# A change to a kernel

A Trainium2 kernel in raw Bass. Each change is traced through the code before it is run; then its result is given, and at the end why.

## The inputs

From the reference program:

~~~python
kernel_name = 'mk_cond_resid_d4_seqx_r4_27de65'
~~~

The reference program's inputs, by name, type and shape:

~~~text
x: float32 [8, 256, 1024]
condB_codebook: float32 [8]
itok_B_0_7: int32 [8]
itok_B_0_23: int32 [8]
itok_B_0_15: int32 [8]
L0_cond_weight: float32 [1024, 1024]
L0_cond_scale_log: float32 [1024, 8, 1]
L0_cond_lora_A: float32 [64, 1024]
L0_cond_lora_B: float32 [1024, 64]
L1_cond_W: float32 [1024, 1024]
L1_cond_Wr: float32 [8, 1024]
L1_cond_A: float32 [8, 16, 1024]
L1_cond_B: float32 [8, 1024, 16]
L2_cond_W: float32 [1024, 1024]
L2_cond_b: float32 [1024]
L2_cond_lora_As: float32 [32, 1024, 16]
L2_cond_lora_Bs: float32 [32, 16, 1024]
L3_cond_weight: float32 [16, 1024, 1024]
~~~

## The kernel

This version passes the check below. Parts that the changes do not touch are left out, as marked.

~~~python
from contextlib import ExitStack
import concourse.bass as bass
from concourse import mybir
F32 = mybir.dt.float32
F32R = mybir.dt.float32r
I32 = mybir.dt.int32
ALU = mybir.AluOpType
ACT = mybir.ActivationFunctionType
AX_X = mybir.AxisListType.X
P = 128
D = 1024
KT = D // P
NB = 8
# ... lines 14 to 17 left out
R1 = 16
ER = NE * R1
R0 = 64
R2 = 16
NL = 8
U0 = D
A0 = U0 + NB * R2
EC = A0 + ER + NE
EW = EC + R2
TW = ER + NE + R2
SLOT = [7 if i == 1 else 3 + i // 2 if i % 2 else i // 2 for i in range(NB)]
TILE_AT = [A0, A0 - R2]
A_AT, WR_AT, NOW_AT = [0, R2], [ER, R2 + ER], [ER + NE, 0]
LEFT = [(0, 384), (384, 512), (896, 256)]
RIGHT = [(0, 384), (384, 512), (896, 392)]
assert sum(LEFT[2]) == A0 and sum(RIGHT[2]) == EC
# ... lines 34 to 40 stand in the diff
ROUNDS = LEVELS + 5
CHUNKS = ([(0, m, c) for c in range(3) for m in range(2)] + [(0, m, c) for m in range(2, KT) for c in range(3)]
          + [(1, m, c) for m in range(KT) for c in ((2, 0, 1) if m == KT - 1 else (0, 1, 2))])
N1 = 3 * KT
TILE_DONE = [max(n for n, (s, m, _) in enumerate(CHUNKS) if (s, m) == divmod(i, KT)) + 1 for i in range(2 * KT)]
# ... lines 46 to 55 stand in the diff
    beats = iter([("beat", p, r) for p in range(PAIRS) for r in range(ROUNDS)])
    def some(n):
# ... lines 58 to 70 stand in the diff
        plan += [("w1", m + 1) if m + 1 < KT else ("w0", 0)]
        done = [("f", n) for n in range(3 * m - 3, 3 * m)]
        for n, beat in enumerate(some(ROUNDS_IN[m])):
            plan += done[n:n + 1] + [beat]
        plan += done[ROUNDS_IN[m]:]
    for c in range(3):
        plan += [("e1", c, kk) for kk in range(3)] + [("f", chunk_number(0, KT - 1, c)), ("e1", c, 3)]
    plan += [("w0", 1)] + some(ROUNDS_IN[KT])
    for m in range(1, KT):
        if m + 1 < KT:
            plan += [("w0", m + 1)]
        plan += [("f", N1 + 3 * m - 3 + i) for i in range(3)] + some(ROUNDS_IN.get(KT + m, 0))
        if m == 4:
            plan += [("lbias",)]
        if m == 6:
            plan += [("x", i) for i in range(4)]
    for c in (2, 0, 1):
        plan += [("e2", c, kk) for kk in range(3)] + [("f", chunk_number(1, KT - 1, c)), ("e2", c, 3)]
        plan += [("banks", chunk_number(1, KT - 1, c))]
    return plan
def build(nc, x, cb, lang, id2, id3, w0, scale_log, lora_a, lora_bt, w1, wrt, at, bcat,
          w2t, b, las, lbs, w3t, y):
    plan = phase1_plan()
    with ExitStack() as ctx:
        def sb(name, shape, dt):
            return ctx.enter_context(nc.sbuf_tensor(name, shape, dt))
        def sem(name):
            return ctx.enter_context(nc.semaphore(name))
        with ExitStack() as whole:
            def place(name, shape):
                return whole.enter_context(nc.sbuf_tensor(name, shape, F32))
            e_lo_w = place("e_both_w", [P, 2, KT, EW])[:, 1, :, :]
            mid_w = place("e_mid_w", [P, KT * EC + R2 * 2])
            w0_w = place("w0_w", [P, KT, D])
            ring_lo_w = place("ring_lo_w", [P, 4, 512])
            xraw = place("xraw", [P, 2, D])
        e_both = sb("e_both", [P, 2, KT, EW], F32R)
        mid = sb("e_mid", [P, KT * EC + R2 * 2], F32R)
        x_both = sb("x_both", [P, KT, D], F32R)
        ring_lo = sb("ring_lo", [P, 4, 512], F32R)
        x_pair = sb("x_pair", [P, 2, D], F32R)
        ring_hi = sb("ring_hi", [P, 4, 512], F32R)
        raw = sb("raw", [P, RAW, D], F32)
        tmp = sb("tmp", [P, 4, 512], F32)
        bc_hi = sb("bc_hi", [P, D], F32R)
        bc_lo = sb("bc_lo", [P, D], F32R)
# ... lines 117 to 120 left out
        ident = sb("ident", [P, P], F32)
# ... lines 122 to 126 left out
        thr = sb("thr", [P, NL], F32)
# ... lines 128 to 133 left out
        ids_sb = sb("ids_sb", [1, 2, NB], I32)
# ... lines 135 to 138 left out
        ps = ctx.enter_context(nc.psum_tensor("ps", [P, 8, 512], F32))
# ... lines 140 to 150 left out
        h2_tok = scales[:, :, :, :].rearrange("p a k e -> p (a k e)").rearrange("p (t c) -> p t c", t=4)
        gt_hi, gt_lo = bc_hi[:, 0:TG], bc_lo[:, 0:TG]
        bs_half = [bc_hi[0:96, TG:D], bc_lo[0:96, TG:D]]
        stack_b, stack_a, stack_al = bc_hi, bc_lo, x_pair[:, 1, :]
        acc = [tmp[:, 2 * i:2 * i + 2, :].rearrange("p a c -> p (a c)") for i in range(2)]
        def ring(of, i):
            return of[:, 2 * (i % 2):2 * (i % 2) + 2, :].rearrange("p a (c t) -> p (a c) t", t=P)
        def delta_of(p):
            return raw[:, 2 * (p % 2):2 * (p % 2) + 2, :].rearrange("p a (c t) -> p (a c) t", t=2 * P)
        bcat_up = e_mid[:, 7, 0:D].rearrange("p (k t) -> p k t", t=P)
        bcat_down = e_mid[:, 6, 0:D].rearrange("p (k t) -> p k t", t=P)
        bcat_raw = e_mid_w[:, 6, 0:D].rearrange("p (k t) -> p k t", t=P)
        def w1_raw(m):
            return w0_w[:, 6 + m % 2, :].rearrange("p (k t) -> p k t", t=P)
        def w0_raw(m):
            return w0_w[:, m, :].rearrange("p (k t) -> p k t", t=P)
# ... lines 167 to 174 stand in the diff
        s_w2 = [sem(f"s_w2_{i}") for i in range(9)]
        s_as = sem("s_as")
        s_a = sem("s_a")
        s_w1 = [sem(f"s_w1_{i}") for i in range(2)]
        s_w0 = [sem(f"s_w0_{m}") for m in range(KT)]
        s_w1_first = sem("s_w1_first")
        first_up = sem("first_up")
# ... lines 182 to 189 stand in the diff
        bcat_hi = sem("bcat_hi")
        bcat_lo = sem("bcat_lo")
        w2_diag = sem("w2_diag")
        w2_hi = sem("w2_hi")
        w2_lo = sem("w2_lo")
        as_hi = sem("as_hi")
        as_lo = sem("as_lo")
        a_hi = sem("a_hi")
        a_lo = sem("a_lo")
        ring_diag = sem("ring_diag")
        ring_up = sem("ring_up")
        ring_down = sem("ring_down")
        br_mm = sem("br_mm")
        br_up = sem("br_up")
        br_down = sem("br_down")
# ... lines 205 to 215 left out
        s_ident = sem("s_ident")
# ... lines 217 to 236 left out
        gt_done = sem("gt_done")
        part_done = sem("part_done")
        tok_done = sem("tok_done")
        h2_clear = sem("h2_clear")
        h2_tok_done = sem("h2_tok_done")
        h2t_mm = sem("h2t_mm")
        h2_hi_done = sem("h2_hi_done")
        h2_done = sem("h2_done")
        x3_mm = sem("x3_mm")
        x3_hi_done = sem("x3_hi_done")
        x3_done = sem("x3_done")
        y_mm = sem("y_mm")
        y_free = sem("y_free")
        y_even = sem("y_even")
        y_odd = sem("y_odd")
# ... lines 252 to 257 stand in the diff
        def w2_piece(c, kk):
            c0, w = LEFT[c]
            return slice(2 * kk, KT if c == 2 else 2 * kk + 2), slice(c0, min(c0 + w, D))
        def w2_diagonals(c, kk):
            return [k for k in range(KT) if CHUNK_OF[k] == c and (c == 2 or k // 2 == kk) and k != DVE_DIAG]
        def w2_diag_count(c, kk):
            order = [(i, j) for i in range(3) for j in W2_ORDER[i]]
            return sum(len(w2_diagonals(*piece)) for piece in order[:order.index((c, kk)) + 1])
        def step_of(p, r, i):
            return 2 * (ROUNDS * p + r) + i + 1
        def add_of(p, level, i):
            return 2 * ((LEVELS - 1) * p + level - 1) + i + 1
        def load_w2(queue, c, kk):
            ks, cols = w2_piece(c, kk)
# ... lines 272 to 277 stand in the diff
                if m >= 2:
                    sp.wait_ge(ring_down, m - 1)
                sp.dma_start(w1_raw(m), w1[:, m * P:(m + 1) * P].rearrange("(k p) c -> p k c", p=P)
                             ).then_inc(s_w1[m % 2], 16)
# ... lines 282 to 287 stand in the diff
            for kk in W2_ORDER[0][2:]:
                load_w2(sp, 0, kk)
            sp.dma_start(bcat_raw, bcat.rearrange("p (k t) -> p k t", t=P)).then_inc(s_bcat, 16)
# ... lines 291 to 303 stand in the diff
            for i in range(NB):
                a = sp.value_load(ids_sb[0:1, 0, i:i + 1], min_val=0, max_val=las.shape[0] - 1)
                sp.dma_start(as_raw[:, SLOT[i] * P:(SLOT[i] + 1) * P],
                             las[bass.ds(a, 1)].rearrange("a p c -> p (a c)")).then_inc(s_as, 16)
            load_w1(2)
            sp.dma_start(a_raw, at.rearrange("p (k t) -> p k t", t=P)).then_inc(s_a, 16)
            load_w0(2)
            load_w0(3)
            sp.dma_start(wr_raw[:, :, :], wrt).then_inc(s_a, 16)
            sp.dma_start(lang_i[:, :], lang.rearrange("(o n) -> o n", o=1).to_broadcast([P, NB])
                         ).then_inc(s_small, 16)
            sp.dma_start(bias_col[:, :], b).then_inc(s_small, 16)
            for m in range(3, KT):
                load_w1(m)
                if m == 3:
                    sp.wait_ge(as_lo, 1)
                    load_w0(4)
                if m == 4:
                    sp.wait_ge(a_lo, 2)
                    load_w0(5)
            for m in (6, 7):
                sp.wait_ge(ring_down, m + 1)
                load_w0(m)
            def load_x(g, i):
                sp.wait_ge(x_lo_done, 4 * g + i + 1)
                sp.dma_start(xraw[:, i % 2, :], x[bass.ds(g, 1), :, i * D:(i + 1) * D]
                             .rearrange("g p c -> p (g c)")).then_inc(s_x[i % 2], 16)
            def load_w3(g, j, k):
                slot = k % RAW
                a = sp.value_load(ids_sb[0:1, 1, bass.ds(2 * g + j, 1)], min_val=0,
                                  max_val=w3t.shape[0] - 1)
                sp.wait_ge(w3_lo, 2 * (16 * g + 8 * j + k + 1))
                sp.dma_start(raw[:, slot, :], w3t[bass.ds(a, 1), k * P:(k + 1) * P, :]
                             .rearrange("a p c -> p (a c)")).then_inc(s_w3[slot], 16)
            def load_bs(g):
                for j in range(2):
                    a = sp.value_load(ids_sb[0:1, 0, bass.ds(2 * g + j, 1)], min_val=0,
                                      max_val=lbs.shape[0] - 1)
                    sp.wait_ge(bs_done, 2 * (g + 1))
                    for c in range(3):
                        sp.dma_start(bs_raw[32 * c + R2 * j:32 * c + R2 * (j + 1), :],
# ... lines 345 to 357 left out
                        load_x(g + 1, 2 + k // 2)
            for i in range(4):
                load_x(0, i)
            with sp.Fori(0, G - 1) as g:
                group(g, False)
            group(G - 1, True)
            for i in (1, 3):
                h, t = divmod(i, 2)
                sp.wait_ge(y_odd, h + 1)
                sp.dma_start(y[4 * G - 2 + t:4 * G - 1 + t, :, h * 512:(h + 1) * 512]
                             .rearrange("t p c -> p (t c)"), tmp[:, i, :]).then_inc(y_out[i], 16)
        @block.gpsimd
        def _(pool):
            pool.memset(ident[:, :], 0.0).then_inc(s_ident, 1)
            pool.iota(iota_i[:, :], pattern=[[1, NE]], base=0, channel_multiplier=0).then_inc(s_iota, 1)
            pool.wait_ge(s_ident, 1)
            pool.affine_select(out=ident[:, :], in_=ident[:, :], compare_op=ALU.not_equal, fill=1.0, base=0,
                               pattern=[[-1, P]], channel_multiplier=1).then_inc(s_ident, 1)
# ... lines 376 to 381 stand in the diff
                if item[0] == "w2":
                    _, c, kk = item
                    for k in w2_diagonals(c, kk):
                        pool.wait_ge(s_w2[4 * c + kk], 16)
                        add_identity(e_lo_w[:, k, k * P:(k + 1) * P]).then_inc(w2_diag, 1)
                elif item[0] == "w1" and item[1] > 0:
# ... lines 388 to 397 stand in the diff
                    add_identity(w0_raw(m)[:, m, :]).then_inc(ring_diag, 1)
            def now(g, first):
                pool.wait_ge(h2t_mm, g)
                for j in range(2):
                    if j == 0:
                        cols, to = bass.ds(U0 + R2 * g, R2), EC
                    else:
                        cols, to = slice(A0 - R2, A0) if first else bass.ds(U0 + 3 * R2 + R2 * g, R2), A0 - R2
                    if j == 1 and first:
                        pool.sem_inc(now_ready, 1)
                    else:
                        pool.tensor_copy(e_both[:, :, :, to:to + R2], e_both[:, :, :, cols]).then_inc(now_ready, 1)
                    own = slice(R2 * j, R2 * (j + 1))
                    pool.tensor_copy(br_now_hi[:, j, own], br_hi[:, cols]).then_inc(now_ready, 1)
                    pool.tensor_copy(br_now_lo[:, j, own], br_lo[:, cols]).then_inc(now_ready, 1)
            def w3_identity(g, j, k):
                slot = k % RAW
                d = raw[:, slot, k * P:(k + 1) * P]
                pool.wait_ge(s_w3[slot], 16 * (4 * g + 2 * j + k // RAW + 1))
                pool.tensor_tensor(d, d, ident[:, :], ALU.add).then_inc(w3_diag, 1)
            def group(g, last):
                for j in range(2):
                    for k in range(KT):
                        w3_identity(g, j, k)
                        if j == 0 and k == 5 and not last:
                            now(g + 1, False)
            pool.wait_ge(br_down, 3)
            pool.wait_ge(e2_down, 4)
            now(0, True)
            pool.wait_ge(q_dve, step_of(PAIRS - 1, ROUNDS - 1, 1))
            pool.memset(h2_tok[:, :, :], 0.0).then_inc(h2_clear, 1)
            with pool.Fori(0, G - 1) as g:
                group(g, False)
# ... lines 431 to 446 stand in the diff
                act.wait_ge(s_w2[4 * c + kk], 16)
                if w2_diagonals(c, kk):
                    act.wait_ge(w2_diag, w2_diag_count(c, kk))
                if (c, kk) == (0, DVE_DIAG // 2):
                    act.wait_ge(w2_diag_dve, 1)
                act.activation(e_hi[:, ks, cols], e_lo_w[:, ks, cols], ACT.Copy).then_inc(w2_hi, 1)
            def split_ring(i, whole):
                if i == 0:
                    act.wait_ge(first_diag, 1)
                else:
                    act.wait_ge(ring_diag, i)
                if i >= 2:
                    act.wait_ge(chunk_mm, TILE_DONE[i - 2])
                ks = slice(0, KT if i else 4)
                act.activation(ring(ring_hi, i)[:, ks, :], whole[:, ks, :], ACT.Copy).then_inc(ring_up, 1)
# ... lines 462 to 467 left out
                                       bias=dif[:, LEVELS - 1 - level:LEVELS - level]).then_inc(q_add, 1)
            def evac(n):
                step, m, c = CHUNKS[n]
                c0, w = (LEFT, RIGHT)[step][c]
                act.wait_ge(chunk_mm, n + 1)
                act.activation((e_mid_w, e_lo_w)[step][:, m, c0:c0 + w], ps[:, CHUNK_BANK[n], 0:w],
                               ACT.Copy).then_inc(chunk_out, 1)
            def split_x(g, i):
                act.wait_ge(s_x[i % 2], 16 * (2 * g + i // 2 + 1))
                act.activation(x_hi[:, 2 * i:2 * i + 2, :], xraw[:, i % 2, :].rearrange("p (c t) -> p c t", c=2),
                               ACT.Copy).then_inc(x_hi_done, 1)
            for item in plan:
                what = item[0]
                if what == "delta":
                    delta(item[1])
# ... lines 483 to 493 stand in the diff
                    split_ring(item[1], w1_raw(item[1]))
                elif what == "w0":
                    split_ring(KT + item[1], w0_raw(item[1]))
                elif what == "br":
                    c0, w = LEFT[item[1]]
                    act.wait_ge(br_mm, item[1] + 1)
                    act.activation(br_hi[:, c0:c0 + w], ps[:, BR_BANK[item[1]], 0:w], ACT.Copy).then_inc(br_up, 1)
                elif what == "thr":
                    act.wait_ge(s_scale, 32)
                    act.activation(scl[:, :, :], scl[:, :, :], ACT.Exp).then_inc(s_exp, 1)
                elif what == "as":
                    act.wait_ge(s_as, 16 * NB)
                    act.activation(e_hi[:, :, U0:A0].rearrange("p k (b r) -> p k b r", b=NB),
                                   as_raw.rearrange("p (b k r) -> p k b r", b=NB, k=KT), ACT.Copy).then_inc(as_hi, 1)
                elif what == "a":
                    act.wait_ge(s_a, 32)
                    act.activation(e_hi[:, :, A0:A0 + ER], a_raw, ACT.Copy).then_inc(a_hi, 1)
                    act.activation(e_hi[:, :, A0 + ER:EC], wr_raw[:, :, :], ACT.Copy).then_inc(a_hi, 1)
                elif what == "beat":
                    if item[1:] == (0, 3):
                        act.wait_ge(s_set, SET_END)
                    beat(*item[1:])
                elif what == "f":
                    evac(item[1])
                elif what == "e1":
                    _, c, kk = item
                    c0, w = RIGHT[c]
                    ks, cols = slice(2 * kk, 2 * kk + 2), slice(c0, min(c0 + w, A0))
                    act.wait_ge(chunk_mm, chunk_number(0, KT - 1, c) + 1)
                    act.wait_ge(chunk_out, chunk_number(0, KT - 1, c) + 1 if kk == 3 else TILE_DONE[KT - 2])
                    act.activation(e_hi[:, ks, cols], e_mid_w[:, ks, cols], ACT.Copy).then_inc(e1_up, 1)
                elif what == "e2":
                    _, c, kk = item
                    c0, w = RIGHT[c]
                    ks, cols = slice(2 * kk, 2 * kk + 2), slice(c0, c0 + w)
                    act.wait_ge(chunk_mm, chunk_number(1, KT - 1, c) + 1)
                    act.wait_ge(chunk_out, chunk_number(1, KT - 1, c) + 1 if kk == 3 else TILE_DONE[2 * KT - 2])
                    act.activation(e_hi[:, ks, cols], e_lo_w[:, ks, cols], ACT.Copy).then_inc(e2_up, 1)
                elif what == "x":
                    act.wait_ge(ring_down, 2 * KT)
                    split_x(0, item[1])
                elif what == "banks":
                    act.wait_ge(chunk_out, item[1] + 1)
                    act.sem_inc(y_free, {0: 5, 1: 1, 2: 2}[CHUNK_BANK[item[1]]])
                    if CHUNK_BANK[item[1]] == 2:
                        act.sem_inc(y_mm, 4)
            def split_w3(g, j, k):
                act.wait_ge(w3_diag, 16 * g + 8 * j + k + 1)
                for h in range(2):
# ... lines 543 to 550 left out
                    act.activation(ring_hi[:, (2 * k + h) % 4, :], raw[:, k % RAW, h * 512:(h + 1) * 512],
                                   ACT.Copy).then_inc(w3_hi, 1)
            def y_evac(g, j, i):
# ... lines 554 to 557 left out
                act.activation(tmp[:, i, :], ps[:, Y_BANKS[j][2 * t + h], :], ACT.Copy).then_inc(y_free, 1)
# ... lines 559 to 561 left out
            def y_last(i):
# ... lines 563 to 565 left out
                act.activation(tmp[:, i, :], ps[:, Y_BANKS[1][2 * t + h], :], ACT.Copy).then_inc(y_even, 1)
# ... lines 567 to 569 left out
            def group(g, last):
# ... lines 571 to 573 left out
                act.activation(tok, ps[:, 4:8, TW:2 * TW], ACT.Copy).then_inc(part_done, 1)
                act.wait_ge(tok_done, g + 1)
                act.wait_ge(h2_clear, 1)
                for j in range(2):
                    act.activation(h2_tok[:, 2 * j:2 * j + 2, R2 * j:R2 * (j + 1)],
                                   tok[:, 2 * j:2 * j + 2, NOW_AT[j]:NOW_AT[j] + R2], ACT.Copy).then_inc(h2_tok_done, 1)
# ... lines 580 to 582 left out
                for h in range(2):
                    act.activation(bs_half[h], bs_raw[:, h * 512:(h + 1) * 512], ACT.Copy).then_inc(bs_hi1, 1)
                act.wait_ge(gt_mm, g + 1)
                act.activation(gt_hi, ps[:, 7, :], ACT.Copy).then_inc(gt_hi_done, 1)
                act.wait_ge(h2t_mm, g + 1)
                act.activation(h2_k[0:32, :], ps[0:32, 5, :], ACT.Copy, scale=2.0).then_inc(h2_hi_done, 1)
                act.activation(h2_k[32:64, :], ps[0:32, 5, :], ACT.Copy, scale=2.0).then_inc(h2_hi_done, 1)
                for m in range(KT):
                    act.wait_ge(x3_mm, KT * g + m + 1)
                    act.activation(x3_hi[:, m, :], ps[:, m % 5, :], ACT.Identity,
# ... lines 593 to 619 left out
        def _(dve):
# ... lines 621 to 625 left out
            def minus(out, whole, hi):
                return dve.tensor_tensor(out, whole, hi.bitcast(F32), ALU.subtract)
            def thresholds():
# ... lines 629 to 639 left out
                def s(i):
                    return thr[:, i:i + 1]
# ... lines 642 to 659 left out
                dve.wait_ge(s_bias, 2)
                dve.tensor_tensor(lbias[:, :, :], iota_f[:, :].unsqueeze(1).to_broadcast([P, NB, NE]),
                                  lang_f[:, :].unsqueeze(2).to_broadcast([P, NB, NE]), ALU.is_equal).then_inc(s_bias, 1)
                dve.wait_ge(s_bias, 3)
                dve.tensor_scalar(lbias[:, :, :], lbias[:, :, :], 5.0, None, ALU.mult).then_inc(s_bias, 1)
            def split_ring(i, whole):
                dve.wait_ge(ring_up, i + 1)
                ks = slice(0, KT if i else 4)
                minus(ring(ring_lo, i)[:, ks, :], whole[:, ks, :], ring(ring_hi, i)[:, ks, :]).then_inc(ring_down, 1)
            def beat(p, r):
                level = r - 2
                for i in range(2):
                    m = 2 * p + i
                    q = w0_raw(m)
                    qf = w0_w[:, m, :]
                    dl = delta_of(p)[:, :, i * P:(i + 1) * P]
# ... lines 676 to 682 stand in the diff
                    else:
                        dve.wait_ge(q_dve, step_of(p, r - 1, i))
                    if r == 1:
                        ins = dve.tensor_tensor(q, q, rscl[:, :, m:m + 1].to_broadcast([P, KT, P]), ALU.mult)
                    elif level == 0:
                        ins = dve.tensor_scalar(acc[i], qf, thr[:, k:k + 1], dif[:, k:k + 1], ALU.is_gt, ALU.mult)
                    elif 1 <= level < LEVELS:
                        ins = dve.scalar_tensor_tensor(out=acc[i], in0=qf, scalar=thr[:, k:k + 1], in1=acc[i],
                                                       op0=ALU.is_gt, op1=ALU.mult)
                    elif r == ROUNDS - 3:
                        ins = dve.scalar_tensor_tensor(out=acc[i], in0=acc[i], scalar=cbt[:, 1, 0:1], in1=qf,
                                                       op0=ALU.add, op1=ALU.subtract)
                    elif r == ROUNDS - 2:
                        ins = dve.tensor_tensor(acc[i], acc[i], qf, ALU.add)
                    elif r == ROUNDS - 1:
                        for kt in range(KT):
# ... lines 699 to 702 left out
            def split_x(g, i):
                dve.wait_ge(x_hi_done, 4 * g + i + 1)
                minus(x_lo[:, 2 * i:2 * i + 2, :], xraw[:, i % 2, :].rearrange("p (c t) -> p c t", c=2),
                      x_hi[:, 2 * i:2 * i + 2, :]).then_inc(x_lo_done, 1)
            n_w2 = n_e1 = n_e2 = 0
            for item in plan:
                what = item[0]
                if what == "w1_first":
                    dve.wait_ge(s_w1_first, 16)
                    dve.tensor_copy(ring(ring_hi, 0)[:, 4:KT, :], w1_raw(0)[:, 4:KT, :]).then_inc(first_up, 1)
                    dve.wait_ge(first_up, 1)
                    minus(ring(ring_lo, 0)[:, 4:KT, :], w1_raw(0)[:, 4:KT, :], ring(ring_hi, 0)[:, 4:KT, :]
                          ).then_inc(first_down, 1)
                elif what == "w1_diag":
                    dve.wait_ge(s_w1[0], 16)
                    dve.wait_ge(s_ident, 4)
                    dve.tensor_tensor(w1_raw(0)[:, 0, :], w1_raw(0)[:, 0, :], ident[:, :], ALU.add
                                      ).then_inc(first_diag, 1)
                elif what == "w2_diag":
                    dve.wait_ge(s_w2[DVE_DIAG // 2], 16)
                    d = e_lo_w[:, DVE_DIAG, DVE_DIAG * P:(DVE_DIAG + 1) * P]
                    dve.tensor_tensor(d, d, ident[:, :], ALU.add).then_inc(w2_diag_dve, 1)
# ... lines 725 to 735 stand in the diff
                    dve.wait_ge(w2_hi, n_w2)
                    minus(e_lo[:, ks, cols], e_lo_w[:, ks, cols], e_hi[:, ks, cols]).then_inc(w2_lo, 1)
                elif what == "w1":
                    split_ring(item[1], w1_raw(item[1]))
                elif what == "w0":
                    split_ring(KT + item[1], w0_raw(item[1]))
                elif what == "br":
                    c0, w = LEFT[item[1]]
                    dve.wait_ge(br_up, item[1] + 1)
                    minus(br_lo[:, c0:c0 + w], ps[:, BR_BANK[item[1]], 0:w], br_hi[:, c0:c0 + w]).then_inc(br_down, 1)
                elif what == "thr":
                    thresholds()
                elif what == "lbias":
                    language_bias()
                elif what == "as":
                    dve.wait_ge(as_hi, 1)
                    minus(e_lo[:, :, U0:A0].rearrange("p k (b r) -> p k b r", b=NB),
                          as_raw.rearrange("p (b k r) -> p k b r", b=NB, k=KT),
                          e_hi[:, :, U0:A0].rearrange("p k (b r) -> p k b r", b=NB)).then_inc(as_lo, 1)
                elif what == "a":
                    dve.wait_ge(a_hi, 2)
                    minus(e_mid[:, :, A0:A0 + ER], a_raw, e_hi[:, :, A0:A0 + ER]).then_inc(a_lo, 1)
                    minus(e_mid[:, :, A0 + ER:EC], wr_raw[:, :, :], e_hi[:, :, A0 + ER:EC]).then_inc(a_lo, 1)
                elif what == "beat":
                    beat(*item[1:])
                    if item[1:] == (PAIRS - 1, 0):
                        dve.sem_inc(x_lo_done, X_CREDIT)
                    if item[1:] == (PAIRS - 1, ROUNDS - 1):
                        dve.wait_ge(q_dve, step_of(PAIRS - 1, ROUNDS - 1, 1))
                        dve.sem_inc(w3_lo, W3_CREDIT)
                elif what == "e1":
                    _, c, kk = item
                    c0, w = RIGHT[c]
                    n_e1 += 1
                    ks, cols = slice(2 * kk, 2 * kk + 2), slice(c0, min(c0 + w, A0))
                    dve.wait_ge(e1_up, n_e1)
                    minus(e_mid[:, ks, cols], e_mid_w[:, ks, cols], e_hi[:, ks, cols]).then_inc(e1_down, 1)
                elif what == "e2":
                    _, c, kk = item
                    c0, w = RIGHT[c]
                    n_e2 += 1
                    ks, cols = slice(2 * kk, 2 * kk + 2), slice(c0, c0 + w)
                    dve.wait_ge(e2_up, n_e2)
                    minus(e_lo[:, ks, cols], e_lo_w[:, ks, cols], e_hi[:, ks, cols]).then_inc(e2_down, 1)
                elif what == "x":
                    split_x(0, item[1])
            dve.wait_ge(chunk_out, 2 * N1)
            dve.sem_inc(bs_done, BS_CREDIT)
            def split_w3(g, j, k):
                for h in range(2):
# ... lines 786 to 788 left out
                    minus(ring_lo[:, s4, :], raw[:, k % RAW, h * 512:(h + 1) * 512],
                          ring_hi[:, s4, :]).then_inc(w3_lo, 1)
            def gating(g):
# ... lines 792 to 797 left out
                dve.tensor_tensor(tok, ps[:, 4:8, 0:TW], tok, ALU.add).then_inc(tok_done, 1)
# ... lines 799 to 834 left out
            def group(g, last):
# ... lines 836 to 838 left out
                for h in range(2):
                    dve.wait_ge(bs_hi1, 2 * g + h + 1)
                    v = bs_half[h][32:64, :]
                    minus(v, bs_raw[32:64, h * 512:(h + 1) * 512], v).then_inc(bs_done, 1)
                dve.wait_ge(gt_hi_done, g + 1)
                minus(gt_lo, ps[:, 7, :], gt_hi).then_inc(gt_done, 1)
                dve.wait_ge(h2_hi_done, 2 * (g + 1))
                dve.scalar_tensor_tensor(out=h2_k[64:96, :], in0=ps[0:32, 5, :], scalar=2.0,
                                         in1=h2_k[0:32, :].bitcast(F32), op0=ALU.mult, op1=ALU.subtract
                                         ).then_inc(h2_done, 1)
                for m in range(KT):
                    dve.wait_ge(x3_hi_done, KT * g + m + 1)
                    dve.scalar_tensor_tensor(out=x3_lo[:, m, :], in0=ps[:, m % 5, :], scalar=bias_col[:, m:m + 1],
# ... lines 852 to 859 left out
                    if k in (5, 6) and not last:
                        split_x(g + 1, k - 3)
                if last:
                    for i in (1, 3):
                        dve.wait_ge(y_mm, 4 + 8 * G - 4 + i + 1)
                        dve.wait_ge(y_out[i], Y_CREDIT + 16 * (2 * G - 1))
                        dve.tensor_copy(tmp[:, i, :], ps[:, Y_BANKS[1][2 * (i % 2) + i // 2], :]).then_inc(y_odd, 1)
            with dve.Fori(0, G - 1) as g:
                group(g, False)
            group(G - 1, True)
        @block.tensor
        def _(pe):
            def product(out, a, b_, start, stop, **kw):
                pe.matmul(out, a[0], b_[0], start=start, stop=False, **kw)
                pe.matmul(out, a[0], b_[1], start=False, stop=False, **kw)
# ... lines 875 to 886 stand in the diff
                                    skip_group_check=True)
                ins.then_inc(delta_mm, 1)
            def wait_left(c, k):
                if c == 2 and k == 0:
                    pe.wait_ge(w2_lo, 9)
                    pe.wait_ge(as_lo, 1)
                elif c < 2 and k % 2 == 0:
                    pe.wait_ge(w2_lo, 4 * c + W2_ORDER[c].index(k // 2) + 1)
            def br(c):
# ... lines 896 to 901 stand in the diff
                    ins = product(ps[:, BR_BANK[c], 0:w], (bcat_up[:, k, :], bcat_down[:, k, :]),
                                  (e_hi[:, k, c0:c0 + w], e_lo[:, k, c0:c0 + w]), k == 0, k == KT - 1)
                ins.then_inc(br_mm, 1)
            def chunk(n):
                step, m, c = CHUNKS[n]
                c0, w = (LEFT, RIGHT)[step][c]
# ... lines 908 to 913 stand in the diff
                    pe.wait_ge(chunk_out, {4: 1, 5: 2, 6: 3, 8: 4, 9: 5}.get(n, n - 5))
                if n == N1:
                    pe.wait_ge(a_lo, 2)
                ks = [2 * kk + i for kk in (W2_ORDER[0] if n == 0 else range(4)) for i in range(2)]
                for k in ks:
                    if (step, m) == (0, 0):
                        wait_left(c, k)
                    if n == 0 and k in (0, 2):
                        pe.wait_ge(ring_down, 1)
                    if n == 0 and k == 4:
                        pe.wait_ge(first_down, 1)
                    if n >= N1 and m == 0 and k % 2 == 0:
                        pe.wait_ge(e1_down, 4 * c + k // 2 + 1)
                    ins = product(ps[:, CHUNK_BANK[n], 0:w], (ring(ring_hi, i)[:, k, :], ring(ring_lo, i)[:, k, :]),
                                  (e_hi[:, k, c0:c0 + w], (e_lo, e_mid)[step][:, k, c0:c0 + w]),
                                  k == ks[0], k == ks[-1])
# ... lines 930 to 956 stand in the diff
                pe.wait_ge(y_free, KT * g + 8)
                for k in range(KT):
                    for t in range(4):
                        cols, ecols = slice(t * P, (t + 1) * P), slice(TILE_AT[t // 2], TILE_AT[t // 2] + TW)
                        pe.matmul(ps[:, 4 + t, 0:2 * TW].rearrange("p (h c) -> p h c", h=2), x_hi[:, k, cols],
                                  e_both[:, :, k, ecols], start=k == 0, stop=False, skip_group_check=True)
                        ins = pe.matmul(ps[:, 4 + t, 0:TW], x_lo[:, k, cols], e_hi[:, k, ecols],
                                        start=False, stop=k == KT - 1, skip_group_check=True)
                ins.then_inc(t_done, 1)
            def x3_main(g, m):
                if m < 3:
                    pe.wait_ge(y_free, KT * g + 5 + m)
                if m == 3:
                    pe.wait_ge(e2_down, 12)
                if m >= 5:
                    pe.wait_ge(x3_done, KT * g + m - 4)
                for k in range(KT):
# ... lines 974 to 976 left out
                    cols = slice(m * P, (m + 1) * P)
                    ins = product(ps[:, m % 5, :], (e_hi[:, k, cols], e_lo[:, k, cols]),
# ... lines 979 to 981 left out
            def x3_gate(g, m):
                cols = slice(m * P, (m + 1) * P)
                product(ps[:, m % 5, :], (br_hi[:, cols], br_lo[:, cols]), (gt_hi, gt_lo), False, False,
                        skip_group_check=True)
            def x3_close(g, m):
                ins = pe.matmul(ps[:, m % 5, :], bs_half[m // 4][:, (m % 4) * P:(m % 4 + 1) * P], h2_k[:, :],
                                start=False, stop=True, skip_group_check=True)
                ins.then_inc(x3_mm, 1)
            def turn_h2(g):
                pe.wait_ge(h2_tok_done, 2 * (g + 1))
                for t in range(4):
                    pe.matmul(ps[0:32, 5, t * P:(t + 1) * P], h2_tok[:, t, :], ident[:, :],
                              start=t == 0, stop=False, is_transpose=True, skip_group_check=True)
            def turn_g(g):
                pe.wait_ge(g_done, 4 * (g + 1))
                for t in range(4):
                    at = A_AT[t // 2]
                    ins = pe.transpose(ps[:, 7, t * P:(t + 1) * P], tok[:, t, at:at + ER], ident[:, :])
                ins.then_inc(gt_mm, 1)
            def h2_add(g):
                pe.wait_ge(gt_done, g + 1)
                for j in range(2):
                    cols = slice(2 * j * P, 2 * (j + 1) * P)
                    ins = product(ps[0:32, 5, cols], (br_now_hi[:, j, :], br_now_lo[:, j, :]),
                                  (gt_hi[:, cols], gt_lo[:, cols]), False, True, skip_group_check=True)
                ins.then_inc(h2t_mm, 1)
            def y_product(g, j):
                banks = Y_BANKS[j]
                for k in range(KT):
                    if j == 0:
                        pe.wait_ge(x3_done, KT * g + max(k + 1, 5))
                    for h in range(2):
                        pe.wait_ge(w3_lo, W3_CREDIT + 32 * g + 16 * j + 2 * k + h + 1)
                        s4 = (2 * k + h) % 4
                        for t in range(2):
                            cols = slice((2 * j + t) * P, (2 * j + t + 1) * P)
                            ins = product(ps[:, banks[2 * t + h], :], (x3_hi[:, k, cols], x3_lo[:, k, cols]),
# ... lines 1019 to 1053 left out
def kernel(**inputs):
# ... lines 1055 to 1059 left out
    arrays = {
# ... lines 1061 to 1067 left out
        "lora_a": a["L0_cond_lora_A"],
        "lora_b_t": a["L0_cond_lora_B"].T,
        "w1": a["L1_cond_W"],
# ... lines 1071 to 1083 left out
    y = nc.dram_tensor("y", (NB * TB // P, P, D), mb.dt.float32, kind="ExternalOutput").ap()
    build(nc, *aps, y)
    r = run_bass_kernel_spmd(nc, [arrays], core_ids=[0])
    return r.results[0]["y"].reshape(NB, TB, D)
~~~

## The check

Each version is built for the chip and then run in the instruction-level simulator with its race detector on. The run must end, and the outputs must be finite and agree with the reference within bounds. A version can fail by a data race, a semaphore race, a deadlock, NaN or inf, wrong values, a read of memory that it has not written, or a refusal by the build. The simulator fills memory that was never written with NaN and refuses most reads of bytes that still belong to an earlier tile.

## Change 1, to the kernel above

~~~diff
--- before.py
+++ after.py
@@ -34,7 +34,7 @@
 CHUNK_OF = [0, 0, 0, 1, 1, 1, 1, 2]
 W2_ORDER = [(2, 3, 1, 0), (0, 1, 2, 3), (0,)]
 RAW = 4
-WARM_UP = (9, 2, 3, 2)
+WARM_UP = 8
 DVE_DIAG = 1
 LEVELS = NL - 1
 PAIRS = KT // 2
@@ -46,10 +46,15 @@
 BR_AFTER = {0: 0, 2: 1, 4: 2}
 BR_BANK = [1, 4, 1]
 CHUNK_BANK = [0, 2, 3, 5, 0, 2] + [(n + 3) % 6 for n in range(6, 2 * N1)]
-LORA_AFTER = {3: 4, 4: 5, 5: 6, 6: 7, 8: 8, 9: 9, 11: 10, 12: 11, 15: 12, 16: 13, 18: 14, 19: 15}
+LORA_EARLY = [0, 1, 4, 5, 2, 3, 6, 7]
+LORA_AFTER = {8: 8, 9: 9, 11: 10, 12: 11, 15: 12, 16: 13, 18: 14, 19: 15}
 ROUNDS_FIRST = 8
 ROUNDS_IN = {2: 5, 3: 4, 4: 5, 5: 4, 6: 4, 7: 0, 8: 2, 9: 5, 10: 5, 11: 5, 12: 1}
 assert ROUNDS_FIRST + sum(ROUNDS_IN.values()) == PAIRS * ROUNDS
+def lora_number(u):
+    return LORA_EARLY.index(u) if u in LORA_EARLY else u
+def lora_bank(u):
+    return LORA_EARLY.index(u) if u in LORA_EARLY else 6 + u % 2
 def chunk_number(step, m, c):
     return CHUNKS.index((step, m, c))
 def phase1_plan():
@@ -58,13 +63,15 @@
         return [next(beats) for _ in range(n)]
     def deltas(*units):
         return [("delta", u) for u in units]
-    plan = [("w1_first",), ("w2", 0, W2_ORDER[0][0]), ("w1_diag",), ("w2", 0, W2_ORDER[0][1]), ("w1", 0), ("w2_diag",)]
-    plan += [("w2", 0, kk) for kk in W2_ORDER[0][2:]] + [("bcat",), ("w1", 1), ("f", 0)]
-    plan += [("w2", 1, 0), ("w2", 1, 1), ("br", 0), ("w2", 1, 2), ("w2", 1, 3), ("lora",), ("f", 1), ("thr",)]
-    plan += [("f", 2)] + deltas(0, 1, 2, 3) + [("w2", 2, 0)] + some(2) + [("as",), ("br", 1)] + some(2) + [("f", 3)]
-    plan += deltas(4) + some(1) + [("w1", 2), ("f", 4)] + some(1) + deltas(5) + some(1) + [("br", 2)]
-    plan += some(1) + [("f", 5)]
-    plan += deltas(6) + [("w1", 3)] + some(1) + deltas(7) + some(1) + [("a",)] + some(ROUNDS_IN[2] - 2)
+    early = iter(deltas(*LORA_EARLY))
+    plan = [("lora_first",), next(early), ("w1_first",), ("w2", 0, W2_ORDER[0][0]), ("w1_diag",)]
+    plan += [("w2", 0, W2_ORDER[0][1]), ("w1", 0), ("w2_diag",)]
+    plan += [("w2", 0, kk) for kk in W2_ORDER[0][2:]] + [("bcat",), next(early), next(early), ("w1", 1), ("f", 0)]
+    plan += [("w2", 1, 0), next(early), ("w2", 1, 1), ("br", 0), next(early), ("w2", 1, 2), ("w2", 1, 3)]
+    plan += [("thr",), ("lora",), ("f", 1)] + list(early) + [("w2", 2, 0), ("as",)] + some(2) + [("f", 2)]
+    plan += some(2) + [("br", 1)] + some(1) + [("f", 3)] + some(1) + [("w1", 2), ("f", 4)] + some(2) + [("br", 2)]
+    plan += some(0) + [("f", 5)]
+    plan += [("w1", 3)] + some(2) + [("a",)] + some(ROUNDS_IN[2] - 2)
     late = {3: (8, 9), 4: (10, 11), 6: (12, 13), 7: (14, 15)}
     for m in range(3, KT):
         plan += deltas(*late.get(m, ()))
@@ -167,8 +174,8 @@
         as_raw = w0_w[:, 4, :]
         a_raw = w0_w[:, 5, :].rearrange("p (k t) -> p k t", t=P)
         s_ids = sem("s_ids")
-        s_lora_b = sem("s_lora_b")
-        s_lora_a = sem("s_lora_a")
+        s_lora_b = [sem(f"s_lora_b{h}") for h in range(2)]
+        s_lora_a = [sem(f"s_lora_a{h}") for h in range(2)]
         s_scale = sem("s_scale")
         s_small = sem("s_small")
         s_bcat = sem("s_bcat")
@@ -182,8 +189,11 @@
         first_diag = sem("first_diag")
         w2_diag_dve = sem("w2_diag_dve")
         first_down = sem("first_down")
-        lora_hi = sem("lora_hi")
-        lora_lo = sem("lora_lo")
+        lora_a_hi = sem("lora_a_hi")
+        lora_a_low = sem("lora_a_low")
+        lora_a_lo = sem("lora_a_lo")
+        lora_b_hi = sem("lora_b_hi")
+        lora_b_lo = sem("lora_b_lo")
         lora_clear = sem("lora_clear")
         delta_mm = sem("delta_mm")
         delta_out = sem("delta_out")
@@ -252,6 +262,7 @@
         y_out = [sem(f"y_out{i}") for i in range(4)]
         block = ctx.enter_context(nc.Block())
         SET_END, BIAS_END = 19, 4
+        HALF = [slice(0, 512), slice(512, D)]
         Y_BANKS = [[3, 4, 5, 6], [0, 2, 1, 7]]
         X_CREDIT, W3_CREDIT, BS_CREDIT, Y_CREDIT = 2, 2 * RAW, 2, 16
         GATE_STEPS, GATE_DV = 21, 14
@@ -272,6 +283,8 @@
             queue.dma_start(e_lo_w[:, ks, cols],
                          w2t[ks.start * P:ks.stop * P, cols].rearrange("(k p) c -> p k c", p=P)
                          ).then_inc(s_w2[4 * c + kk], 16)
+        def load_lora_a(queue, h):
+            queue.dma_start(xraw[0:R0, 1, HALF[h]], lora_a[:, HALF[h]]).then_inc(s_lora_a[h], 16)
         @block.sync
         def _(sp):
             def load_w1(m):
@@ -282,6 +295,7 @@
             def load_w0(m):
                 sp.dma_start(w0_raw(m), w0[:, m * P:(m + 1) * P].rearrange("(k p) c -> p k c", p=P)
                              ).then_inc(s_w0[m], 16)
+            load_lora_a(sp, 0)
             sp.dma_start(w1_raw(0)[:, 4:KT, :], w1[512:D, 0:P].rearrange("(k p) c -> p k c", p=P)).then_inc(s_w1_first, 16)
             load_w2(sp, 0, W2_ORDER[0][1])
             sp.dma_start(w1_raw(0)[:, 0:4, :], w1[0:512, 0:P].rearrange("(k p) c -> p k c", p=P)).then_inc(s_w1[0], 16)
@@ -291,13 +305,13 @@
             load_w1(1)
             for kk in range(4):
                 load_w2(sp, 1, kk)
-            sp.dma_start(xraw[0:R0, 0, :], lora_bt).then_inc(s_lora_b, 16)
-            for half in (slice(0, R0), slice(R0, P)):
-                sp.dma_start(xraw[half, 1, :], lora_a).then_inc(s_lora_a, 16)
+            load_lora_a(sp, 1)
             sp.dma_start(scl[:, :, :], scale_log).then_inc(s_scale, 16)
             sp.dma_start(cbt[:, 0, :], cb.rearrange("(o n) -> o n", o=1).to_broadcast([P, NL])
                          ).then_inc(s_scale, 16)
             load_w2(sp, 2, 0)
+            sp.dma_start(ids_sb[0:1, 0, :], id2.rearrange("(o n) -> o n", o=1)).then_inc(s_ids, 16)
+            sp.dma_start(ids_sb[0:1, 1, :], id3.rearrange("(o n) -> o n", o=1)).then_inc(s_ids, 16)
             load_w0(0)
             load_w0(1)
             sp.wait_ge(s_ids, 32)
@@ -376,6 +390,8 @@
             pool.memset(br_now_hi[:, :, :].bitcast(F32), 0.0).then_inc(s_ident, 1)
             pool.memset(br_now_lo[:, :, :].bitcast(F32), 0.0).then_inc(s_ident, 1)
             pool.wait_ge(s_ident, 4)
+            pool.memset(stack_al[R0:P, :].bitcast(F32), 0.0).then_inc(lora_clear, 1)
+            pool.wait_ge(lora_clear, 1)
             def add_identity(d):
                 return pool.tensor_tensor(d, d, ident[:, :], ALU.add)
             for item in plan:
@@ -388,10 +404,6 @@
                     m = item[1]
                     pool.wait_ge(s_w1[m % 2], 16 * (m // 2 + 1))
                     add_identity(w1_raw(m)[:, m, :]).then_inc(ring_diag, 1)
-                elif item[0] == "lora":
-                    pool.wait_ge(lora_hi, 2)
-                    pool.memset(stack_al[R0:P, :].bitcast(F32), 0.0).then_inc(lora_clear, 1)
-                    pool.wait_ge(lora_clear, 1)
                 elif item[0] == "w0":
                     m = item[1]
                     pool.wait_ge(q_dve, step_of(m // 2, ROUNDS - 1, m % 2))
@@ -431,16 +443,16 @@
             group(G - 1, True)
         @block.scalar
         def _(act):
+            for h in range(2):
+                act.dma_start(xraw[0:R0, 0, HALF[h]], lora_bt[:, HALF[h]]).then_inc(s_lora_b[h], 16)
             load_w2(act, 0, W2_ORDER[0][0])
-            act.dma_start(ids_sb[0:1, 0, :], id2.rearrange("(o n) -> o n", o=1)).then_inc(s_ids, 16)
-            act.dma_start(ids_sb[0:1, 1, :], id3.rearrange("(o n) -> o n", o=1)).then_inc(s_ids, 16)
             def delta(u):
                 p, q = divmod(u, 4)
-                act.wait_ge(delta_mm, u + 1)
+                act.wait_ge(delta_mm, lora_number(u) + 1)
                 if p >= 2:
                     act.wait_ge(q_dve, step_of(p - 2, ROUNDS - 1, 1))
                 act.activation(delta_of(p)[:, 2 * q:2 * q + 2, :],
-                               ps[:, 6 + u % 2, :].rearrange("p (k t) -> p k t", t=2 * P), ACT.Copy,
+                               ps[:, lora_bank(u), :].rearrange("p (k t) -> p k t", t=2 * P), ACT.Copy,
                                scale=0.5).then_inc(delta_out, 1)
             def split_w2(c, kk):
                 ks, cols = w2_piece(c, kk)
@@ -483,11 +495,17 @@
                 elif what == "bcat":
                     act.wait_ge(s_bcat, 16)
                     act.activation(bcat_up, bcat_raw, ACT.Copy).then_inc(bcat_hi, 1)
+                elif what == "lora_first":
+                    act.wait_ge(s_lora_b[0], 16)
+                    act.activation(stack_b[0:R0, HALF[0]], xraw[0:R0, 0, HALF[0]], ACT.Copy).then_inc(lora_b_hi, 1)
+                    act.wait_ge(s_lora_a[0], 16)
+                    act.activation(stack_a[R0:P, HALF[0]], xraw[0:R0, 1, HALF[0]], ACT.Copy).then_inc(lora_a_low, 1)
+                    act.wait_ge(s_lora_b[1], 16)
+                    act.activation(stack_b[0:R0, HALF[1]], xraw[0:R0, 0, HALF[1]], ACT.Copy).then_inc(lora_b_hi, 1)
                 elif what == "lora":
-                    act.wait_ge(s_lora_b, 16)
-                    act.activation(stack_b[0:R0, :], xraw[0:R0, 0, :], ACT.Copy).then_inc(lora_hi, 1)
-                    act.wait_ge(s_lora_a, 32)
-                    act.activation(stack_a[:, :], xraw[:, 1, :], ACT.Copy).then_inc(lora_hi, 1)
+                    act.wait_ge(s_lora_a[1], 16)
+                    act.activation(stack_a[0:R0, HALF[1]], xraw[0:R0, 1, HALF[1]], ACT.Copy).then_inc(lora_a_hi, 1)
+                    act.activation(stack_a[R0:P, HALF[1]], xraw[0:R0, 1, HALF[1]], ACT.Copy).then_inc(lora_a_low, 1)
                 elif what == "w2":
                     split_w2(*item[1:])
                 elif what == "w1":
@@ -676,7 +694,7 @@
                     k = LEVELS - 1 - level
                     if r == 0:
                         dve.wait_ge(s_w0[m], 16)
-                        dve.wait_ge(delta_out, 4 * (p + 1))
+                        dve.wait_ge(delta_out, max(4 * (p + 1), len(LORA_EARLY)))
                         ins = dve.tensor_tensor(q, q, dl, ALU.add)
                     elif 1 <= level < LEVELS:
                         dve.wait_ge(q_add, add_of(p, level, i))
@@ -725,11 +743,19 @@
                 elif what == "bcat":
                     dve.wait_ge(bcat_hi, 1)
                     minus(bcat_down, bcat_raw, bcat_up).then_inc(bcat_lo, 1)
+                elif what == "lora_first":
+                    dve.wait_ge(s_lora_a[0], 16)
+                    dve.tensor_copy(stack_a[0:R0, HALF[0]], xraw[0:R0, 1, HALF[0]]).then_inc(lora_a_hi, 1)
+                    dve.wait_ge(lora_a_hi, 1)
+                    dve.wait_ge(lora_a_low, 1)
+                    minus(stack_al[0:R0, HALF[0]], xraw[0:R0, 1, HALF[0]], stack_a[0:R0, HALF[0]]).then_inc(lora_a_lo, 1)
+                    for h in range(2):
+                        dve.wait_ge(lora_b_hi, h + 1)
+                        minus(stack_b[R0:P, HALF[h]], xraw[0:R0, 0, HALF[h]], stack_b[0:R0, HALF[h]]).then_inc(lora_b_lo, 1)
                 elif what == "lora":
-                    dve.wait_ge(lora_hi, 1)
-                    minus(stack_b[R0:P, :], xraw[0:R0, 0, :], stack_b[0:R0, :]).then_inc(lora_lo, 1)
-                    dve.wait_ge(lora_hi, 2)
-                    minus(stack_al[0:R0, :], xraw[0:R0, 1, :], stack_a[0:R0, :]).then_inc(lora_lo, 1)
+                    dve.wait_ge(lora_a_hi, 2)
+                    dve.wait_ge(lora_a_low, 2)
+                    minus(stack_al[0:R0, HALF[1]], xraw[0:R0, 1, HALF[1]], stack_a[0:R0, HALF[1]]).then_inc(lora_a_lo, 1)
                 elif what == "w2":
                     n_w2 += 1
                     ks, cols = w2_piece(*item[1:])
@@ -875,12 +901,12 @@
                 return pe.matmul(out, a[1], b_[0], start=False, stop=stop, **kw)
             def lora(u):
                 p, q = divmod(u, 4)
-                if u >= 2:
+                if u >= len(LORA_EARLY):
                     pe.wait_ge(delta_out, u - 1)
                 a_cols = slice(2 * P * p, 2 * P * (p + 1))
                 for i in range(2):
                     k = 2 * q + i
-                    out, b_cols = ps[:, 6 + u % 2, 2 * P * i:2 * P * (i + 1)], slice(k * P, (k + 1) * P)
+                    out, b_cols = ps[:, lora_bank(u), 2 * P * i:2 * P * (i + 1)], slice(k * P, (k + 1) * P)
                     pe.matmul(out, stack_b[:, b_cols], stack_a[:, a_cols], start=i == 0, stop=False,
                               skip_group_check=True)
                     ins = pe.matmul(out, stack_b[:, b_cols], stack_al[:, a_cols], start=False, stop=True,
@@ -896,6 +922,8 @@
                 c0, w = LEFT[c]
                 if c == 0:
                     pe.wait_ge(bcat_lo, 1)
+                if c < 2:
+                    pe.wait_ge(delta_out, BR_BANK[c] + 1)
                 if c == 2:
                     pe.wait_ge(br_down, 1)
                 for k in range(KT):
@@ -908,6 +936,8 @@
                 i = KT * step + m
                 if (step, m) != (0, 0):
                     pe.wait_ge(ring_down, i + 1)
+                if n < 4:
+                    pe.wait_ge(delta_out, CHUNK_BANK[n] + 1)
                 if n in (7, 10):
                     pe.wait_ge(br_down, 2 if n == 7 else 3)
                 elif n >= 4:
@@ -930,27 +960,24 @@
                     if n == 2 * N1 - 3 and k == 0:
                         ins.then_inc(ring_free, 2 * KT - 2)
                 ins.then_inc(chunk_mm, 1)
-            def warm_up(n):
-                for _ in range(n):
-                    pe.matmul(ps[:, 7, 0:P], ident[:, :], ident[:, :], start=True, stop=True)
             pe.wait_ge(s_ident, 4)
-            warm_up(WARM_UP[0])
-            pe.wait_ge(s_w1_first, 16)
-            warm_up(WARM_UP[1])
-            pe.wait_ge(s_w2[W2_ORDER[0][0]], 16)
-            warm_up(WARM_UP[2])
-            pe.wait_ge(w2_hi, 1)
-            warm_up(WARM_UP[3])
+            for _ in range(WARM_UP):
+                pe.matmul(ps[:, 7, 0:P], ident[:, :], ident[:, :], start=True, stop=True)
+            pe.wait_ge(lora_clear, 1)
+            pe.wait_ge(lora_a_low, 1)
+            pe.wait_ge(lora_a_lo, 1)
+            for n, u in enumerate(LORA_EARLY):
+                if n % 4 == 0:
+                    pe.wait_ge(lora_b_lo, n // 4 + 1)
+                lora(u)
             for n in range(2 * N1):
                 chunk(n)
-                if n == 2:
-                    pe.wait_ge(lora_lo, 2)
-                    pe.wait_ge(lora_clear, 1)
-                    for u in range(4):
-                        lora(u)
                 if n in BR_AFTER:
                     br(BR_AFTER[n])
                 if n in LORA_AFTER:
+                    if LORA_AFTER[n] == len(LORA_EARLY):
+                        pe.wait_ge(lora_a_lo, 2)
+                        pe.wait_ge(lora_a_low, 2)
                     lora(LORA_AFTER[n])
             def low_rank(g):
                 pe.wait_ge(now_ready, 6 * (g + 1))
~~~

### Trace

1. The hunks in order.
- `WARM_UP` becomes the integer 8.
- `LORA_EARLY`, a shorter `LORA_AFTER`, `lora_number`, `lora_bank`: eight early units use PSUM banks 0 to 7.
- Plan: new `lora_first`, deltas spread early, `thr`, `as`, `f 2` moved.
- `s_lora_a`, `s_lora_b` become pairs; five LoRA semaphores replace two.
- `HALF` and `load_lora_a` into `xraw[0:R0, 1, HALF[h]]`.
- SP: A halves and `ids_sb` loads. ScalarE: B halves.
- Pool: the `stack_al[R0:P]` memset moves to the start.
- ScalarE: `delta` renumbered; `lora_first` and `lora` copies.
- VectorE: `delta_out` wait at `r == 0`; `lora_first` and `lora`.
- TensorE: new bank waits in `br`, `chunk`, the one in `lora` now only from unit 8 on; shorter warm-up; early LoRA loop.

2. Aliasing. `xraw` is the fifth `place` tensor and `x_pair` the fifth `sb` tensor, both `[P, 2, D]`, so `stack_al` lies on `xraw[:, 1, :]`. Does the early memset meet a DMA? The memset covers partitions 64 to 127; `load_lora_a` now writes only partitions 0 to 63. The dropped `pool.wait_ge(lora_hi, 2)` guarded a ScalarE read of partitions 64 to 127, which is gone. The two writes are disjoint, and TensorE waits `lora_clear >= 1`.

3. In-place write of half 0. VectorE's `minus(stack_al[0:R0, HALF[0]], ...)` overwrites raw A. Its other readers are VectorE's copy (`lora_a_hi >= 1`) and ScalarE's copy into `stack_a[R0:P]` (`lora_a_low >= 1`); both waits precede the subtraction. For half 1 both readers are on ScalarE, behind `s_lora_a[1] >= 16`, and VectorE waits `lora_a_hi >= 2` and `lora_a_low >= 2`. No reader is overtaken.

4. `lora_a_hi` has two incrementing engines. Can ScalarE's increment meet VectorE's wait for 1? ScalarE's `lora` follows `delta(0)`, which waits `delta_mm >= 1`. TensorE raises that only after `pe.wait_ge(lora_a_lo, 1)`, and VectorE raises `lora_a_lo` after passing `dve.wait_ge(lora_a_hi, 1)`. Only the VectorE increment can exist at that wait. Each `s_lora_*` semaphore has one DMA and a wait of 16; `s_ids` has two DMAs and SP waits for 32 before `value_load`.

5. Operands of the early units.
- n = 0 to 3: u = 0, 1, 4, 5, so q = 0, 1, 0, 1 and k = 0 to 3. B columns 0 to 511 need `lora_b_lo >= 1`, waited at n = 0.
- n = 4 to 7: u = 2, 3, 6, 7, so k = 4 to 7. B columns 512 to 1023 need `lora_b_lo >= 2`, waited at n = 4.
- p is 0 or 1, so `a_cols` is 0:256 or 256:512, inside half 0.

`stack_b[0:R0]` is covered through `dve.wait_ge(lora_b_hi, h + 1)`. `stack_a[0:R0]` is covered through `lora_a_lo >= 1` and `stack_a[R0:P]` through `lora_a_low >= 1`. Units 8 to 15 read columns 512 to 1023, behind the waits for 2 placed before `lora(8)`. Every operand has a writer under its own name.

6. Bank reuse. ScalarE runs the deltas in `LORA_EARLY` order, so increment n + 1 of `delta_out` frees bank n.
- Chunks 0 to 3 use banks 0, 2, 3, 5 and wait for 1, 3, 4, 6.
- `br(0)` uses bank 1 and waits for 2; `br(1)` uses bank 4 and waits for 5.
- Chunk 4 (bank 0) waits `chunk_out >= 1`; chunk 7 (bank 4) waits `br_down >= 2`.
- `lora(8)` uses bank 6 and waits for 7; `lora(9)` uses bank 7 and waits for 8; `lora(15)` uses bank 7 and waits for 14, the read of unit 13.

The warm-up and u = 7 both write bank 7. The Trainium skill, "PSUM — Partial Sum Buffer", states that matmuls start and complete in program order. In each unit `start=i == 0` clears the bits of the bank, so the i = 1 columns are overwritten and stale data is not added. Each bank has one user at a time.

7. `delta_mm`. u = 0 waits for 1, u = 4 for 3, u = 7 for 8, u = 8 for 9, matching TensorE's order, with the bank taken from the same index. Pair 0 needs units 0 to 3, complete at increment 6; pair 1 is complete at 8. `max(4 * (p + 1), 8)` gives 8, 8, 12, 16, sufficient in all four cases.

8. Beat count. The `some` calls give 2 + 2 + 1 + 1 + 2 + 0 = 8, equal to `ROUNDS_FIRST`, then 2 + 3 = 5, equal to `ROUNDS_IN[2]`. Beat 12, the last of pair 0, still precedes `delta(8)` and its `q_dve` wait.

9. Can a cycle of waits form? All eight early units depend only on DMAs, Pool's opening instructions up to the `stack_al` memset and `lora_first`, the first plan item on both engines. So no early unit on TensorE depends on a chunk.
- Chunk 0 needs delta 1, placed second in the plan.
- `br(0)` and chunk 1 need deltas 2 and 3, placed before `("w1", 1)` and `("f", 0)`.
- Chunk 2 needs delta 4 and `w2_lo >= 8`, both ahead of `("f", 2)`. Between them `("br", 0)` and `("f", 1)` need only earlier TensorE work.
- Chunk 3 needs delta 6, which follows `("f", 1)` and precedes `("f", 3)`.
- Chunk 4 needs `w2_lo >= 9` and `as_lo`, both now earlier. The `s_as` loads sit behind `s_ids` alone.

The order of `w2` pieces, `f` items and `br` items is unchanged, so their counters hold. Most of `thresholds()` and ScalarE's `beat` are left out; `thr` still precedes every beat. The printed waits form no cycle.

10. Removed TensorE waits of the warm-up: `s_w1_first`, `s_w2[2]`, `w2_hi`. They paced matmuls that read only `ident`. Chunk 0's own reads are held by `wait_left`, `ring_down >= 1` and `first_down >= 1`, which lie downstream of those three.

11. Legality and values. The DMAs are plain copies on SP and ScalarE. Both SBUF inputs of each new `minus` start at partition 0. New is the ScalarE copy from partitions 0:64 to 64:128. The Trainium skill does not say whether ScalarE limits such a shift. The printed code holds a ScalarE shift of 32 partitions (`h2_k[32:64]` from `ps[0:32]`), but not this size, so the point stays slightly open. Five semaphores are added; the total cannot be formed because declarations are left out. The stacks still give B_hi·A_hi + B_lo·A_hi + B_hi·A_lo. A rounding difference between the two engines' A_hi copies touches only the small B_lo term.

12. Weighing. No race, unwritten read or cycle follows from the printed lines. Two points remain possible but unsupported: a build refusal of the 64-partition ScalarE shift, or of the larger semaphore count. The riskiest new access is the in-place overwrite of raw A through `stack_al[0:R0, HALF[0]]`, closed by `dve.wait_ge(lora_a_low, 1)`. Next is chunk 3 entering bank 5, closed by `pe.wait_ge(delta_out, CHUNK_BANK[n] + 1)`. The version is expected to pass.

Verdict before the run: it passes the check (chance of passing: 85 in 100).

### Result

The version passed the check. It also gave the right result on a Trainium2 chip.

## Why change 1 passed

A near version failed with a data race:

~~~text
RaceCondition: Serialization hazard (Pool instruction with Q7 core 4 writing SBUF partitions 64-79 then Pool instruction with Q7 core 0 writing SBUF partitions 64-79): the earlier instruction is Pool instruction #8 and engine Pool is only synchronized with Pool instructions through #5 when the current instruction issues; two Q7 cores both reading, or both writing, the same 16 SBUF partitions at the same time can corrupt data and hang the Pool engine (seen on trn2 hardware). Make the Pool engine wait for the earlier instruction's completion before it issues the current one.
Earlier instruction:
[cut]
~~~

From that version to this one:

~~~diff
--- before.py
+++ after.py
@@ -388,8 +388,9 @@
             pool.affine_select(out=ident[:, :], in_=ident[:, :], compare_op=ALU.not_equal, fill=1.0, base=0,
                                pattern=[[-1, P]], channel_multiplier=1).then_inc(s_ident, 1)
-            pool.memset(stack_al[R0:P, :].bitcast(F32), 0.0).then_inc(lora_clear, 1)
             pool.memset(br_now_hi[:, :, :].bitcast(F32), 0.0).then_inc(s_ident, 1)
             pool.memset(br_now_lo[:, :, :].bitcast(F32), 0.0).then_inc(s_ident, 1)
             pool.wait_ge(s_ident, 4)
+            pool.memset(stack_al[R0:P, :].bitcast(F32), 0.0).then_inc(lora_clear, 1)
+            pool.wait_ge(lora_clear, 1)
             def add_identity(d):
                 return pool.tensor_tensor(d, d, ident[:, :], ALU.add)
~~~

The weakest place was the Pool memset of `stack_al[R0:P, :]`, moved to the start of the Pool stream. It covers partitions 64 to 127 only. The message names Q7 core 0 and core 4 both writing partitions 64-79. The instruction texts are cut. The core 0 write is this memset: it is the one early Pool write that starts at partition 64, and the one that the diff moves. The core 4 write is the earlier of the two, so it stood ahead of the memset. That fits `affine_select` on `ident`, the line before it, and rules out the memsets of `br_now_hi` and `br_now_lo`, which follow it in the near version.

The deciding rule comes from the message: two Q7 cores must not write the same 16 partitions at once, even in different tensors. The Trainium skill, "GPSIMD Engine Reference", states that consecutive Pool instructions are no barrier between cores. The count runs from the instruction's first partition: 64-79 then falls to core 0 in this memset and to core 4 in a full-tile write.

The near version issued the memset with no wait on either side. On trn2 this has been seen to corrupt data and hang the engine, as the message says; the near version was not run on a chip. Here `pool.wait_ge(s_ident, 4)` completes all four earlier `s_ident` instructions first, and `pool.wait_ge(lora_clear, 1)` holds back the following `add_identity`. In the original kernel the same `lora_clear` wait followed the memset. Ahead of it stood `pool.wait_ge(lora_hi, 2)`, with ScalarE's `lora` copies behind its waits on `w2_diag` and `ring_diag`. Whether either wait could be dropped alone: not run. The chip run gave the right result.

The trace in hindsight. No step's numbers are false. Steps 5 to 7 and 9 carried the forecast: banks, `delta_out` counts and operand halves recount as written. Step 2 checked the moved memset only against the DMA, the dropped ScalarE read and TensorE, never against its Pool neighbours, so the trace missed the place where the near version failed and the two Pool waits that close it. Step 12 ranked other accesses as riskiest. Step 9 rested on the left-out parts of `thresholds()` and ScalarE's `beat`. Step 11 left the semaphore total and the ScalarE copy from partitions 0:64 to 64:128 open; the build accepted both and the chip result was right. No second fault was named.

To carry over. When a Pool instruction that writes only part of the partitions, starting above 0, is moved or added, check that a Pool wait on completion or an explicit Pool drain stands between it and the full-tile Pool writes before and after it, even when they target different tensors.
